# A change to a kernel

A Trainium2 kernel in raw Bass. Each change is traced through the code before it is run; then its result is given, and at the end why.

## The inputs

From the reference program:

~~~python
kernel_name = 'mk_gnn_resnorm_d4_gnn_r32_0a8a3d'
~~~

The reference program's inputs, by name, type and shape:

~~~text
x: float32 [3125, 256]
src: int32 [50000]
dst: int32 [50000]
edge_attr_10: float32 [50000, 10]
edge_attr_4: float32 [50000, 4]
L0_gnn_w_in: float32 [256, 256]
L0_gnn_b_in: float32 [256]
L0_gnn_ln1_g: float32 [2, 256]
L0_gnn_ln1_b: float32 [2, 256]
L0_gnn_ln2_g: float32 [2, 256]
L0_gnn_ln2_b: float32 [2, 256]
L0_gnn_wq: float32 [2, 256, 256]
L0_gnn_bq: float32 [2, 256]
L0_gnn_wk: float32 [2, 256, 256]
L0_gnn_bk: float32 [2, 256]
L0_gnn_wv: float32 [2, 256, 256]
L0_gnn_bv: float32 [2, 256]
L0_gnn_wo: float32 [2, 256, 256]
L0_gnn_bo: float32 [2, 256]
L0_gnn_w1: float32 [2, 256, 1024]
L0_gnn_b1: float32 [2, 1024]
L0_gnn_w2: float32 [2, 1024, 256]
L0_gnn_b2: float32 [2, 256]
L1_gnn_W: float32 [256, 64]
L1_gnn_Wl: float32 [4, 64]
L1_gnn_Wr: float32 [4, 64]
L1_gnn_b: float32 [64]
L2_gnn_W1: float32 [256, 256]
L2_gnn_b1: float32 [256]
L2_gnn_W2: float32 [256, 256]
L2_gnn_b2: float32 [256]
L2_gnn_a: float32 [1]
L3_gnn_w_00_0: float32 [64, 64]
L3_gnn_w_11_0: float32 [64, 64]
L3_gnn_w_01_1: float32 [64, 64]
L3_gnn_w_10_1: float32 [64, 64]
L3_gnn_fc_w1: float32 [10, 64]
L3_gnn_fc_w2: float32 [64, 1]
~~~

## The kernel

This version passes the check below. Parts that the changes do not touch are left out, as marked.

~~~python
import numpy as np
import concourse.bass as bass
from concourse import mybir
F = mybir.dt.float32
I = mybir.dt.int32
BF = mybir.dt.bfloat16
ALU = mybir.AluOpType
ACT = mybir.ActivationFunctionType
AX = mybir.AxisListType.X
NN = 3125
NE = 50000
W = 25
NP = W * 128
C = 391
T = 416
G = T // 4
SB = 26
# ... lines 18 to 24 left out
GATHERS = {"k0": 5, "k1": 5, "l1": 6, "l3": 3}
VRING = 8
EDGE = ("k0", "v0", "k1", "v1", "l1", "l3")
NODES = NP * NP
# ... lines 29 to 31 left out
KG = 98
# ... lines 33 to 38 left out
class Signal:
    def __init__(self, nc, name, **steps):
        self.sem = nc.alloc_semaphore(name)
        self.base, n = {}, 0
        for stage, k in steps.items():
            self.base[stage] = n
            n += k
    def __call__(self, stage, n):
        return self.sem, self.base[stage] + n
class Landed:
    def __init__(self, nc, name):
        self.sem = nc.alloc_semaphore(name)
# ... lines 51 to 68 left out
        self.eng, self.sem, self.n = eng, sem, 0
# ... lines 70 to 77 left out
def program(nc, a, out):
    V, S, P, GP, SY = nc.vector, nc.scalar, nc.tensor, nc.gpsimd, nc.sync
# ... lines 80 to 123 left out
    ident16 = misc(64, dt=BF)
    flag = misc(1, dt=I)
    B = view(o_B, L + 1)
    SC = view(o_S, T, 16)
# ... lines 128 to 132 left out
    OHT = view(o_oht, 3, 256).bitcast(BF)
    OHB16 = view(o_oh, 3, 512)[:, :, 0:256].bitcast(BF)
    bank = [nc.alloc_psum_tensor(f"bank{i}", [128, 512], F) for i in range(8)]
# ... lines 136 to 139 left out
    KEY = view(o_S + 5896, 392)
# ... lines 141 to 162 left out
    after = view(o_oh, T)
# ... lines 164 to 188 left out
    VR = view(o_big, VRING, 4, 256)
# ... lines 190 to 206 left out
    Q3 = view(o_q, W, 2, 132).bitcast(BF)
    QL = view(o_acc, W, 132).bitcast(BF)
    QWA = view(o_wv, 10, 264)
# ... lines 210 to 224 left out
    HT = view(o_acc + 2048, 8, 512)
# ... lines 226 to 264 left out
    VE = dram("VE", [G, 128, 4, 256])
    X1T = dram("X1T", [NP, 72])
    ATT = dram("ATT", [TABLE, 1])
    AT = ATT.rearrange("n o -> (n o)")[0:NODES].rearrange("(s d) -> s d", d=NP)
    AM = dram("AM", [NP, NP])
    KEYS = dram("KEYS", [KG, 512])
    ATTR = dram("ATTR", [R1, 4])
    YT = dram("YT", [NP, 512])
    def flat(t, ncol):
        return t.rearrange("(p c) k -> p (c k)", c=ncol)
    def rows_bc(ap1, n):
        return ap1.rearrange("(o n) -> o n", o=1).to_broadcast([128, n])
    def kview(ap):
        return ap.rearrange("(k p) n -> p k n", p=128)
    def col(ap1):
        return ap1.rearrange("(k p) -> p k", p=128)
    consts_made = Signal(nc, "consts_made", prep=10)
    pool_set = Signal(nc, "pool_set", prep=7)
    fc_clear = Signal(nc, "fc_clear", v1=2)
    zero_made = Signal(nc, "zero_made", prep=1)
    small_in = Signal(nc, "small_in", prep=24)
    small_out = Signal(nc, "small_out", prep=24)
    flag_made = Signal(nc, "flag_made", prep=1)
    hidden_mm = Signal(nc, "hidden_mm", v1=HIDDEN)
    hidden = Signal(nc, "hidden", v1=HIDDEN)
    radial_mm = Signal(nc, "radial_mm", v1=HIDDEN)
    attr_made = Signal(nc, "attr_made", agg1=1)
    edges_made = Signal(nc, "edges_made", rows=1, keys=1, starts=1, places=1, order=1)
    xx_clear = Signal(nc, "xx_clear", s_in=1, ffn1=1)
    bits = dict(s_in=W, qkv0=W, agg0=W, ffn0=W, qkv1=W, agg1=W, ffn1=W, l1=W, a0=W, a1=W, l3=W)
    ready = Signal(nc, "ready", **(bits | dict(s_in=0)))
    turned = Signal(nc, "turned", **bits)
    copied = Signal(nc, "copied", **bits)
    projected = Signal(nc, "projected", **(bits | dict(qkv0=3 * W, qkv1=3 * W)))
    taken = Signal(nc, "taken", **(bits | dict(qkv0=3 * W, qkv1=3 * W, l3=0)))
    q_scaled = Signal(nc, "q_scaled", qkv0=W, qkv1=W)
    self_made = Signal(nc, "self_made", qkv0=W, qkv1=W)
    q_split = Signal(nc, "q_split", qkv0=5, qkv1=5)
    scan_in = Signal(nc, "scan_in", flags=1, w0=1, w1=1)
    scan_turned = Signal(nc, "scan_turned", flags=7, w0=7, w1=7)
    scan_copied = Signal(nc, "scan_copied", flags=7, w0=7, w1=7)
    back_in = Signal(nc, "back_in", flags=1, w0=1, w1=1)
    back_turned = Signal(nc, "back_turned", flags=SB, w0=SB, w1=SB)
    back_read = Signal(nc, "back_read", flags=SB, w0=SB, w1=SB)
    index_made = Signal(nc, "index_made", prep=1, l1=1)
    exp_made = Signal(nc, "exp_made", w0=1, w1=1)
    acc_clear = Signal(nc, "acc_clear", v0=1, v1=1, l1=1, l3=1)
    stats = Signal(nc, "stats", qkv0=1, ffn0=1, qkv1=1, ffn1=1, l1=5, a0=5, l3=5)
    root = Signal(nc, "root", qkv0=1, ffn0=1, qkv1=1, ffn1=1, l1=5, a0=5, l3=5, out=5)
    stats_out = Signal(nc, "stats_out", out=5)
    gathered = Ring(nc, GATHERS)
# ... lines 316 to 325 stand in the diff
    added = Signal(nc, "added", v0=T, v1=T, l1=T, l3=T)
    v_used = Signal(nc, "v_used", agg0=W, agg1=W)
    ff_mm = Signal(nc, "ff_mm", ffn0=56, ffn1=56)
    ff_gelu = Signal(nc, "ff_gelu", ffn0=56, ffn1=56)
    x1_copied = Signal(nc, "x1_copied", l1=W)
    x1_lr = Signal(nc, "x1_lr", l1=W)
    el_made = Signal(nc, "el_made", l1=1)
    logit_mm = Signal(nc, "logit_mm", l1=G)
    logit = Signal(nc, "logit", l1=G)
    logit_exp = Signal(nc, "logit_exp", l1=G)
    elu_in = Signal(nc, "elu_in", a0=5)
    elu_exp = Signal(nc, "elu_exp", a0=5)
    left_used = Signal(nc, "left_used", h1=5 * (W - 1), h2=5 * (W - 1), h3=5 * (W - 1))
    hop_sum = Signal(nc, "hop_sum", **{h: W for h in HOPS})
    hop_out = Signal(nc, "hop_out", **{h: W for h in HOPS})
    block_turned = Signal(nc, "block_turned", h0=10 * W)
    block_copied = Signal(nc, "block_copied", h0=10 * W)
    w11_scaled = Signal(nc, "w11_scaled", l3=1)
    msg_red = Signal(nc, "msg_red", l3=G)
    normal = Signal(nc, "normal", out=5)
    keys_in, fc_in, attr_in, attr_out, attr_back, zeros_out, sw_out = (
        Landed(nc, n) for n in ("keys_in", "fc_in", "attr_in", "attr_out", "attr_back", "zeros_out", "sw_out"))
    emb_in = [Landed(nc, f"emb_in{k}") for k in range(2)]
    xe_in, xx_in, w_landed = Landed(nc, "xe_in"), Landed(nc, "xx_in"), Landed(nc, "w_landed")
    fetched = [Landed(nc, f"fetched{k}") for k in range(4)]
    tables_out = [Landed(nc, f"tables_out{k}") for k in range(2)]
    ordered = [Landed(nc, f"ordered{k}") for k in range(KS)]
    v_kept = [Landed(nc, f"v_kept{k}") for k in range(5)]
    v_read = [Landed(nc, f"v_read{k}") for k in range(VRING)]
    v_in = [Landed(nc, f"v_in{k}") for k in range(4)]
    t3_in = Landed(nc, "t3_in")
    x1_out = [Landed(nc, f"x1_out{k}") for k in range(4)]
    table_clear = Landed(nc, "table_clear")
    counted = [Landed(nc, f"counted{k}") for k in range(4)]
    left_in = [Landed(nc, f"left_in{k}") for k in range(RIGHT)]
    am_out = [Landed(nc, f"am_out{k}") for k in range(4)]
    y_out = [Landed(nc, f"y_out{k}") for k in range(4)]
    fin = Landed(nc, "fin")
    gen_in = Signal(nc, "gen_in", gen=7)
    gen_sums = Signal(nc, "gen_sums", gen=7, keys=1)
    gen_used = Signal(nc, "gen_used", gen=7)
    gen_place = Signal(nc, "gen_place", gen=2, keys=1, counts=1)
    compared = Signal(nc, "compared", gen=KG)
    krow_in = [Landed(nc, f"krow_in{k}") for k in range(3)]
    keys_out, gen_counted = Landed(nc, "keys_out"), [Landed(nc, f"gen_counted{k}") for k in range(4)]
    gen_zeros, gen_back = Landed(nc, "gen_zeros"), Landed(nc, "gen_back")
    gen_put = [Landed(nc, f"gen_put{k}") for k in range(KS)]
    W_LOADS = dict(layer0=14, ffn0=16, layer1=30, ffn1=32, l1=36, l2=41, l3=45)
    def left_read(n):
        h, part, u = n // (5 * W), n // W % 5, n % W
        if h == 0:
            return block_turned("h0", 2 * n + 2)
        return hop_sum(HOPS[h], 5 * part + 5) if u == W - 1 else left_used(HOPS[h], (W - 1) * part + u + 1)
# ... lines 379 to 385 left out
    def sync_engine():
# ... lines 387 to 408 left out
        SY.wait_ge(*edges_made("rows", 1))
# ... lines 410 to 447 left out
        with SY.If_eq(in_order, 0):
            for i in range(G):
                SY.reg_load(rt, e0.bitcast(I)[0:1, 4 * i:4 * i + 4])
                for j in range(4):
                    if fetch_mine("sp", i, j):
                        first = SY.snap(rt[j], min_val=0, max_val=R2 - 128)
                        SY.dma_start(PA[:, 4 * i + j, :], SW[bass.ds(first, 128), :]).then_inc(fetched[i % 2].sem, 16)
# ... lines 455 to 529 left out
        for h, name in enumerate(HOPS):
# ... lines 531 to 533 left out
            for part in range(5):
                for u in range(W):
                    if n >= RIGHT:
                        SY.wait_ge(*left_read(n - RIGHT))
                    SY.dma_start(LEFT[:, n % RIGHT, :],
                                 (AM if h % 2 else AT)[u * 128:(u + 1) * 128,
                                                       640 * part:640 * (part + 1)]).then_inc(left_in[n % RIGHT].sem, 16)
# ... lines 541 to 559 left out
    def pool_engine():
# ... lines 561 to 577 left out
        GP.iota(iota.bitcast(I), [[1, 128]], base=0, channel_multiplier=0).then_inc(consts_made.sem, 1)
        GP.iota(tstart.bitcast(I), [[128, T]], base=0, channel_multiplier=0).then_inc(consts_made.sem, 1)
        GP.iota(t2.bitcast(I), [[1, C]], base=0, channel_multiplier=C).then_inc(consts_made.sem, 1)
        GP.iota(pcol.bitcast(I), [[0, 1]], base=0, channel_multiplier=1).then_inc(consts_made.sem, 1)
# ... lines 582 to 584 left out
        def clear(pieces):
            for k in pieces:
                if k:
                    GP.wait_ge(*table_clear(k))
                part = every[0:NODES].rearrange("(p c) -> p c", p=128)[:, 3200 * k:3200 * (k + 1)]
                GP.dma_start(part.rearrange("p (a b) -> p a b", b=1600),
# ... lines 591 to 598 left out
        with GP.If_eq(in_order, 0):
            for i in range(G):
                GP.reg_load(rt, e0.bitcast(I)[0:1, 4 * i:4 * i + 4])
                for j in range(4):
                    if fetch_mine("pool", i, j):
                        first = GP.snap(rt[j], min_val=0, max_val=R2 - 128)
                        GP.dma_start(PA[:, 4 * i + j, :], SW[bass.ds(first, 128), :]).then_inc(fetched[2 + i % 2].sem, 16)
# ... lines 606 to 609 left out
        def scatter(targets, source, index, cols, sems, done):
            for c in cols:
# ... lines 612 to 615 left out
                GP.indirect_dma_start(
                    out=targets[k], out_offset=bass.IndirectOffsetOnAxis(ap=index[:, c:c + 1], axis=0),
# ... lines 618 to 622 left out
        with GP.If_ne(unsorted, 0):
# ... lines 624 to 627 left out
            for c in range(C):
                k = c % KS
                GP.wait_ge(*gen_put[k](len(range(k, C, KS)) + len(range(k, c, KS))))
                GP.indirect_dma_start(
                    out=tg2[k], out_offset=bass.IndirectOffsetOnAxis(ap=posi[:, c:c + 1], axis=0),
# ... lines 633 to 635 left out
            for g in range(KG):
# ... lines 637 to 639 left out
                for k in range(4):
                    c = g + KG * k
                    if c < C:
                        GP.indirect_dma_start(
                            out=ATT, out_offset=bass.IndirectOffsetOnAxis(ap=ALONE[:, c:c + 1], axis=0),
# ... lines 645 to 647 left out
        def gather(name, i, table, width, idx, ring_o):
            n = GATHERS[name]
            ring = view(ring_o, n, 4, width)
            for k in range(4):
                GP.indirect_dma_start(
                    out=ring[:, i % n, k, :], out_offset=None, in_=table,
                    in_offset=bass.IndirectOffsetOnAxis(ap=idx[:, 4 * i + k:4 * i + k + 1], axis=0)
                ).then_inc(gathered.sem(name, i), 16)
        GP.wait_ge(*index_made("prep", 1))
        for l in LAYERS:
# ... lines 658 to 666 left out
            if l == 0:
                GP.wait_ge(*zeros_out(4))
                GP.wait_ge(*edges_made("order", 1))
                for c in range(C):
# ... lines 671 to 673 left out
                    GP.indirect_dma_start(
                        out=tg3[k], out_offset=bass.IndirectOffsetOnAxis(ap=poss[:, c:c + 1], axis=0),
                        in_=code[:, c:c + 2], in_offset=None, bounds_check=R2 + 127,
                        compute_op=ALU.add).then_inc(ordered[k].sem, 16)
            else:
                GP.wait_ge(*edges_made("places", 1))
                GP.wait_ge(*table_clear(PIECES + 1))
                for g in range(KG):
                    for k in range(4):
                        c = g + KG * k
                        if c < C:
                            if g:
                                GP.wait_ge(*counted[k](g))
                            GP.indirect_dma_start(
                                out=ATT, out_offset=bass.IndirectOffsetOnAxis(ap=PLACE[:, c:c + 1], axis=0),
# ... lines 689 to 699 left out
        for c in range(T):
            GP.indirect_dma_start(
                out=PA[:, c, 2:6], out_offset=None, in_=ATTR,
                in_offset=bass.IndirectOffsetOnAxis(ap=PA[:, c, 0:1].bitcast(I), axis=0), bounds_check=R1 - 1,
# ... lines 704 to 712 left out
    def vector_engine():
# ... lines 714 to 727 left out
        d.then(V.tensor_copy(ident16, ident))
# ... lines 729 to 737 left out
        V.wait_ge(*edges_made("rows", 1))
# ... lines 739 to 919 left out
        def load_and_project(l):
# ... lines 921 to 927 left out
            def split(w0, w1_):
                q_ = QWA[:, w0 % 10:w0 % 10 + 5, :]
                V.wait_ge(*self_made(name, w1_))
                d.then(V.tensor_copy(Q3[:, w0:w1_, 0, :], q_))
                d.then(V.tensor_tensor(q_, q_, Q3[:, w0:w1_, 0, :], ALU.subtract))
                d.then(V.tensor_copy(Q3[:, w0:w1_, 1, :], q_))
                V.tensor_tensor(QL[:, w0:w1_, :], q_, Q3[:, w0:w1_, 1, :], ALU.subtract).then_inc(q_split.sem, 1)
            def finish(w):
# ... lines 936 to 939 left out
                for k, bb in enumerate((bq, bk_, bv)):
# ... lines 941 to 1006 left out
        def add_to_windows(name, i, width, wi, banks):
            ws = windows_of(V, regs, wi, i)
            for k in range(4):
# ... lines 1010 to 1015 left out
                dst = ACC[:, bass.ds(ws[k], 1), 0:width]
# ... lines 1017 to 1023 left out
                ask(V.tensor_tensor_scan(dv, st, sp, NEG, ALU.add, ALU.max))
                d.then(V.tensor_copy(rowE, bank[4][0:1, 0:128]))
                row = rowAb if back else rowA
                hb = "p (b h) -> p b h"
                re_, rr_, rc_ = rowE.rearrange(hb, h=8), row.rearrange(hb, h=8), rowC.rearrange(hb, h=8)
                hx = rowH.rearrange("p (k h b) -> p k h b", k=3, h=8)
                d.then(V.tensor_copy(hx[:, 0], rr_.rearrange("p b h -> p h b")))
                d.then(V.memset(hx[:, 0, :, 15:16] if back else hx[:, 0, :, 0:1], NEG))
                d.then(V.tensor_copy(hx[:, 1], re_.rearrange("p b h -> p h b")))
                f_ = [rowH[:, k * 128:(k + 1) * 128] for k in range(3)]
                if back:
                    f_ = [x[:, ::-1] for x in f_]
                d.then(V.tensor_tensor_scan(f_[2], f_[0], f_[1], NEG, ALU.add, ALU.max))
                hv = hx[:, 2].rearrange("p h b -> p b h")
                if back:
                    d.then(V.tensor_copy(rc_[:, 0:15], hv[:, 1:16]))
                    ask(V.memset(rc_[:, 15:16], NEG))
                else:
                    d.then(V.tensor_copy(rc_[:, 1:16], hv[:, 0:15]))
                    ask(V.memset(rc_[:, 0:1], NEG))
                d.then(V.tensor_copy(ccol, bank[4][:, 256:257]))
                d.then(V.tensor_tensor_scan(dv, st, sp, ccol, ALU.add, ALU.max))
        def source_place(i):
            b = i // 4
            d.settle()
            if i == 0:
                d.mark(V.memset(posw, 0.0))
            if b == W:
                if i == 4 * W:
                    padded_rows(poss, posw, kw, tw, twi, float(R2)).then_inc(edges_made.sem, 1)
                    V.wait_ge(*edges_made("order", 1))
            elif i % 4 == 0:
                d.mark(V.tensor_scalar(of_bucket, kw, float(b), None, ALU.is_equal))
            elif i % 4 == 1:
                d.mark(V.tensor_tensor_scan(rank, of_bucket, of_bucket, 0.0, ALU.add, ALU.max))
            elif i % 4 == 2:
                d.mark(V.scalar_tensor_tensor(rank, rank, offw[:, b:b + 1], of_bucket, ALU.add, ALU.mult))
            else:
                d.mark(V.tensor_tensor(posw, posw, rank, ALU.add))
        for l in LAYERS:
            if l == 1:
                load_and_project(1)
            name = f"k{l}"
            def k_onehot(i):
                if i >= 3:
                    V.wait_ge(*onehot_mm(name, i - 2))
                make_onehot(name, i, OHB16[:, i % 3, :], locd)
            if l == 1:
                V.wait_ge(*summed("v0", G))
            for i in range(3):
                k_onehot(i)
# ... lines 1075 to 1086 stand in the diff
                    k_onehot(i + 3)
                if l == 0:
# ... lines 1089 to 1095 stand in the diff
            V.tensor_tensor(FB, FB, BB, ALU.max).then_inc(back_in.sem, 1)
            for j in range(SB):
                V.wait_ge(*back_turned(wn, j + 1))
                s_ = SC.rearrange("p (b j) k -> p j b k", j=SB)[:, j]
                pv = bank[j % 4][:, 0:128].rearrange("p (b h) -> p b h", h=8)
                d.mark(V.tensor_tensor(s_[:, :, 0:8], s_[:, :, 0:8], pv, ALU.subtract))
                V.tensor_tensor(s_[:, :, 8:16], s_[:, :, 8:16], pv, ALU.subtract).then_inc(back_read.sem, 1)
            V.wait_ge(*exp_made(wn, 1))
            d.mark(V.tensor_tensor(SC[:, :, 8:16], SC[:, :, 8:16], FL.unsqueeze(2).to_broadcast([128, T, 8]), ALU.mult))
            d.settle()
            if l == 1:
                V.memset(fc1[0:20, :], 0.0).then_inc(fc_clear.sem, 1)
                V.memset(fc2, 0.0).then_inc(fc_clear.sem, 1)
            V.memset(ACC, 0.0).then_inc(acc_clear.sem, 1)
            V.wait_ge(*acc_clear(name, 1))
            def v_onehot(i):
                if i >= 3:
                    V.wait_ge(*summed(name, i - 2))
                make_onehot(name, i, OH[:, i % 3, :], locd)
            v_onehot(0)
            for it in range(G + 1):
                if it < G:
                    V.wait_ge(*v_read[it % VRING](l * len(range(it % VRING, G, VRING)) + it // VRING + 1))
                    if it >= 2:
                        V.wait_ge(*summed(name, it - 1))
                    rows = VR[:, it % VRING]
                    if it < 2:
                        d.mark(V.memset(WV4[it][:, :, 272:273], 1.0))
                    V.tensor_tensor(WV4[it % 2][:, :, 0:256].rearrange("p k (h d) -> p k h d", d=32),
                                    rows.rearrange("p k (h d) -> p k h d", d=32),
                                    SC[:, 4 * it:4 * it + 4, 0:8].unsqueeze(3).to_broadcast([128, 4, 8, 32]),
                                    ALU.mult).then_inc(weighed.sem, 1)
                if it >= 1:
                    add_to_windows(name, it - 1, 273, wd_i, v_banks(l, it - 1))
                if it + 1 < G:
                    v_onehot(it + 1)
            V.wait_ge(*added(name, T))
            if l == 1:
                cst = float(1.0 / np.sqrt(128.0) * 1.679177 / 8.0 / 4.0)
                V.wait_ge(*radial_mm("v1", HIDDEN))
                d.then(V.tensor_scalar(rr, bank[7][:, 0:C], cst, None, ALU.mult))
                V.wait_ge(*attr_in(1))
                V.tensor_tensor(at4, at4, rr.unsqueeze(2).to_broadcast([128, C, 4]), ALU.mult).then_inc(attr_made.sem, 1)
            name = f"agg{l}"
            hd = "p (h d) -> p h d"
            d.mark(V.tensor_scalar(IN_DEG, ACC[:, :, 272], 1.0, None, ALU.max))
            d.then(V.tensor_tensor(RZ, ACC[:, :, 256:264], ACC[:, :, 264:272], ALU.add))
            d.mark(V.reciprocal(IN_DEG, IN_DEG))
            d.then(V.tensor_scalar(RZ, RZ, 1e-30, None, ALU.max))
            d.then(V.reciprocal(RZ, RZ))
            d.then(V.tensor_tensor(H, H, bo.unsqueeze(1).to_broadcast([128, W, 256]), ALU.add))
# ... lines 1147 to 1190 left out
        def norm_windows(name, part):
            ws_ = range(5 * part, 5 * part + 5)
# ... lines 1193 to 1201 left out
            V.wait_ge(*rt_(name, part + 1))
# ... lines 1203 to 1224 left out
        def end0(part):
            hs = H[:, 5 * part:5 * part + 5]
            d.then(V.tensor_tensor(hs, hs, XX1[:, 5 * part:5 * part + 5], ALU.add))
            yield from norm_windows("l1", part)
# ... lines 1229 to 1269 left out
        for it in range(G + 4):
            i = it - 1
            if 0 <= i < G:
                rows = view(o_ring, 6, 4, 72)[:, i % 6]
# ... lines 1274 to 1280 left out
                d.then(V.tensor_tensor(z3, z3, rows[:, :, 64:68], ALU.add))
                V.scalar_tensor_tensor(z, z, 0.2, z, ALU.mult, ALU.max).then_inc(logit.sem, 1)
            i = it - 2
            if 0 <= i < G:
                rows = view(o_ring, 6, 4, 72)[:, i % 6]
# ... lines 1286 to 1291 left out
                for k in range(4):
                    ins = V.tensor_tensor(WV4[i % 2][:, k, 0:256].rearrange("p (h d) -> p h d", h=4),
                                          rows[:, k, 0:64].unsqueeze(1).to_broadcast([128, 4, 64]),
# ... lines 1295 to 1307 left out
        def end1(part):
            w0, w1_ = 5 * part, 5 * part + 5
            t = TA[:, part % 2]
# ... lines 1311 to 1323 left out
            V.wait_ge(*elu_exp("a0", part + 1))
            d.then(V.scalar_tensor_tensor(H[:, w0:w1_], t, -1.0, H[:, w0:w1_], ALU.add, ALU.add))
            yield from norm_windows("a0", part)
# ... lines 1327 to 1340 left out
        def end2(part, r):
            w0, w1_ = 5 * part, 5 * part + 5
# ... lines 1343 to 1346 left out
            ins = prelu(hx, PT[:, part % 2])
            if r == 0:
                ins.then_inc(ready.sem, 5)
            else:
                d.then(ins)
                d.then(V.tensor_tensor(H[:, w0:w1_], H[:, w0:w1_], hx, ALU.add))
                yield from norm_windows("l3", part)
# ... lines 1354 to 1356 left out
        for r in range(2):
# ... lines 1358 to 1364 left out
            get = Ahead(lambda part, r=r: end2(part, r))
# ... lines 1366 to 1401 left out
        for part in range(5):
            w0, w1_ = 5 * part, 5 * part + 5
# ... lines 1404 to 1407 left out
            for _ in norm_windows("out", part):
                pass
    def scalar_engine():
        def copy_turned(name, w, cols):
            S.wait_ge(*turned(name, w + 1))
            if w >= 2:
                S.wait_ge(*projected(name, w - 1))
            S.activation(XT[:, w % 2, 0:cols], bank[w % 2][:, 0:cols], ACT.Copy).then_inc(copied.sem, 1)
        S.wait_ge(*xx_clear("s_in", 1))
        S.dma_start(XX[:, 6:24, :], a["x"][768:3072, :].rearrange("(w p) f -> p w f", p=128)).then_inc(xx_in.sem, 16)
        S.dma_start(XX[0:NN - 3072, 24, :], a["x"][3072:NN, :]).then_inc(xx_in.sem, 16)
        for w in range(W):
            copy_turned("s_in", w, 256)
        def roots(name, part, st_=None):
            S.wait_ge(*(st_ or stats)(name, part + 1))
            w0, w1_ = (0, W) if name[:3] in ("qkv", "ffn") else (5 * part, 5 * part + 5)
            S.activation(RS[:, w0:w1_], MS.rearrange("p (w k) -> p w k", k=2)[:, w0:w1_, 1], ACT.Sqrt,
                         bias=EP).then_inc(root.sem, 1)
        def load_and_project(l):
            name = f"qkv{l}"
            scale = float(1.0 / np.sqrt(32.0))
            roots(name, 0)
            S.wait_ge(*w_landed(W_LOADS[f"layer{l}"]))
            for w in range(W + 1):
                if w < W:
                    S.wait_ge(*turned(name, w + 1))
                    if w >= 2:
                        S.wait_ge(*projected(name, 3 * (w - 2) + 3))
                    for k in range(2):
                        ins = S.activation(XT[:, w % 2, k * 128:(k + 1) * 128], bank[w % 2][:, k * 128:(k + 1) * 128],
                                           ACT.Identity, scale=gb[:, 0, k:k + 1], bias=gb[:, 1, k:k + 1])
                    ins.then_inc(copied.sem, 1)
                if w >= 1:
                    u = w - 1
                    o = OUTB[:, u % 2, :]
                    S.wait_ge(*taken(name, 3 * u + 1))
                    if u // 5 >= 2:
                        S.wait_ge(*q_split(name, u // 5 - 1))
                    S.activation(QWA[:, u % 10, 0:256], o[:, 0:256], ACT.Copy, scale=scale).then_inc(q_scaled.sem, 1)
                    if l == 0:
                        S.wait_ge(*self_made(name, u + 1))
                        S.dma_start(KVT[u * 128:(u + 1) * 128, :], o[:, 256:768]).then_inc(tables_out[u % 2].sem, 16)
        def copy_scan(name, dst):
            for g in range(7):
                q = 4 * g
                n = min(4, SB - q)
                S.wait_ge(*scan_turned(name, g + 1))
                S.activation(dst[:, q * 128:(q + n) * 128], bank[g % 4][:, 0:n * 128], ACT.Copy).then_inc(scan_copied.sem, 1)
        def copy_onehot(name, i):
            S.wait_ge(*onehot_mm(name, i + 1))
            if i >= 3:
# ... lines 1459 to 1465 stand in the diff
        for l in LAYERS:
            if l == 1:
# ... lines 1468 to 1480 stand in the diff
            name = f"v{l}"
            S.wait_ge(*acc_clear(name, 1))
            S.wait_ge(*v_kept[4]((l + 1) * len(range(4, G, 5))))
            for i in range(G):
                if i >= 2:
                    S.wait_ge(*summed(name, i - 1))
                S.activation(WV4[i % 2][:, :, 256:272], SC[:, 4 * i:4 * i + 4, :], ACT.Copy).then_inc(weights_in.sem, 1)
                if l == 1 and i < HIDDEN:
                    S.wait_ge(*hidden_mm("v1", i + 1))
                    if i >= 3:
                        S.wait_ge(*radial_mm("v1", i - 2))
                    S.activation(hid[:, i % 3, :], bank[6][:, 256 * (i % 2):256 * (i % 2) + 256], ACT.Silu,
                                 scale=float(np.float32(1) / np.float32(np.sqrt(10.0)))).then_inc(hidden.sem, 1)
            for w in range(W):
                copy_turned(f"agg{l}", w, 256)
            name = f"ffn{l}"
            roots(name, 0)
            def copy_normed(gr):
                for w in range(gr * 4, min(gr * 4 + 4, W)):
                    S.wait_ge(*turned(name, w + 1))
                    for k in range(2):
                        ins = S.activation(XT4[:, gr % 2, k, (w % 4) * 128:(w % 4) * 128 + 128],
                                           bank[w % 2][:, k * 128:(k + 1) * 128], ACT.Identity,
                                           scale=gb[:, 2, k:k + 1], bias=gb[:, 3, k:k + 1])
                    ins.then_inc(copied.sem, 1)
            copy_normed(0)
            for gr in range(7):
                n = len(range(gr * 4, min(gr * 4 + 4, W))) * 128
                for j in range(8):
                    S.wait_ge(*ff_mm(name, 8 * gr + j + 1))
                    if gr:
                        S.wait_ge(*projected(name, 4 * gr))
                    S.activation(HT[:, j, 0:n], bank[2 + j % 4][:, 0:n], ACT.Gelu, bias=b1c[:, j:j + 1]).then_inc(ff_gelu.sem, 1)
                if gr < 6:
                    copy_normed(gr + 1)
        def steps(name, at_root, w):
            if w == 0:
                if name == "a0":
                    elu(0)
                roots(name, 0)
            if name == "a0" and w % 5 == 1 and w // 5 + 1 < 5:
                elu(w // 5 + 1)
            if w % 5 == at_root and w // 5 + 1 < 5:
                roots(name, w // 5 + 1)
        def elu(part):
            S.wait_ge(*elu_in("a0", part + 1))
            t = TA[:, part % 2]
            S.activation(t, t, ACT.Exp).then_inc(elu_exp.sem, 1)
        for w in range(W):
            if w == 1:
                S.wait_ge(*index_made("l1", 1))
# ... lines 1532 to 1536 left out
        copy_onehot("l1", 0)
        for it in range(G + 4):
            if it + 1 < G:
                copy_onehot("l1", it + 1)
# ... lines 1541 to 1548 left out
            if 0 <= i < G:
# ... lines 1550 to 1552 left out
                S.activation(WV4[i % 2][:, :, 256:260], E4[:, i % 3, :].rearrange("p (k h) -> p k h", h=4),
                             ACT.Copy).then_inc(weights_in.sem, 1)
        for r in range(2):
# ... lines 1556 to 1563 left out
            if r == 0:
                for n in range(10 * W):
# ... lines 1566 to 1569 left out
                    S.activation(AMT[:, n % 4, 0:nb, :], bank[5 + n % 3][:, 0:128 * nb].rearrange("p (b s) -> p b s", s=128),
                                 ACT.Copy).then_inc(block_copied.sem, 1)
# ... lines 1572 to 1574 left out
        for w in range(W + 1):
            if w < W:
# ... lines 1577 to 1580 left out
                S.activation(XT3[0:64, w % 2, :], bank[w % 2][0:64, :], ACT.Copy).then_inc(copied.sem, 1)
            if w >= 1:
# ... lines 1583 to 1586 left out
                S.activation(YB[:, u % 4, :], bank[2 + u % 2][:, :], ACT.Copy).then_inc(y_copied.sem, 1)
        S.wait_ge(*acc_clear("l3", 1))
        S.wait_ge(*attr_back(T))
        for i in range(G):
# ... lines 1591 to 1596 left out
            for k in range(4):
                S.activation(MSG[:, j, k, :].rearrange("p (m o) -> p m o", m=4), r_[:, k, :, 0, :], ACT.Copy,
                             scale=cc[:, k, 0:1])
            for k in (2, 3):
                for m_ in range(3):
                    ins = S.activation(M1[:, j, k, m_ * 64:(m_ + 1) * 64], r_[:, k, 0, 1, :], ACT.Copy,
                                       scale=cc[:, k, 1 + m_:2 + m_])
            ins.then_inc(weights_in.sem, 1)
        for part in range(5):
            roots("out", part, stats_out)
    def v_banks(l, i):
        return [(4 * i + k) % (6 if l else 8) for k in range(4)]
    def x1_copy(w):
# ... lines 1610 to 1612 left out
        S.activation(X1c[0:64, w % 4, :], bank[2 + w % 2][0:64, 128:256], ACT.Copy).then_inc(x1_copied.sem, 1)
    def table_copy(r, w):
        S.wait_ge(*projected(f"a{r}", w + 1))
        S.activation(XS[:, w, :], bank[2 + w % 2][:, 0:256], ACT.Copy).then_inc(taken.sem, 1)
    def blocks(n):
        part, u = n // 2 // W, n // 2 % W
        return 5 * part + 3 * (n % 2), 3 - n % 2, u
    def tensor_engine():
# ... lines 1621 to 1629 left out
        def window_starts(shift):
# ... lines 1631 to 1634 left out
            mm = P.matmul(bank[4][:, 0:T], ones[0:24, :], after[0:24, :], start=True, stop=True)
            if shift:
                mm = P.matmul(bank[3][:, 0:T], shifts[0:24, :], after[0:24, :], start=True, stop=True)
            mm.then_inc(small_out.sem, 1)
# ... lines 1639 to 1642 left out
        with P.If_ne(unsorted, 0):
            for k, b0 in enumerate([*range(0, 128, 25), 0]):
# ... lines 1645 to 1652 left out
            for k in range(4):
                mm = P.transpose(bank[5][0:KG, 128 * k:128 * (k + 1)], KEY[:, KG * k:KG * (k + 1)], ident)
            mm.then_inc(gen_sums.sem, 1)
        P.end_ifs()
        def proj(xt, wt, cols, b_):
            for k in range(2):
                mm = P.matmul(b_[:, 0:cols], xt[:, k * 128:(k + 1) * 128], wt[:, k, :], start=(k == 0), stop=(k == 1))
            return mm
        def turn(name, w, src, b_):
            for k in range(2):
                mm = P.transpose(b_[:, k * 128:(k + 1) * 128], src[:, k * 128:(k + 1) * 128], ident)
            mm.then_inc(turned.sem, 1)
# ... lines 1665 to 1678 left out
        def load_and_project(l):
# ... lines 1680 to 1685 left out
            for w in range(W + 1):
                if w >= 1:
                    u = w - 1
                    P.wait_ge(*copied(name, u + 1))
                    for k, wt in enumerate((wq, wk, wv)):
# ... lines 1691 to 1698 left out
        def to_scan(name, src):
            P.wait_ge(*scan_in(name, 1))
            for g in range(7):
# ... lines 1702 to 1705 left out
                for k in range(n):
                    mm = P.transpose(bank[g % 4][:, k * 128:(k + 1) * 128], src[:, (q + k) * 128:(q + k + 1) * 128], ident)
                mm.then_inc(scan_turned.sem, 1)
# ... lines 1709 to 1713 left out
                P.transpose(bank[j % 4][:, 0:128], src[:, j * 128:(j + 1) * 128], ident).then_inc(back_turned.sem, 1)
        P.wait_ge(*taken("s_in", W))
        answer()
        P.matmul(bank[3][:, 0:25], tri, cnt[:, 0:25], start=True, stop=True)
        P.matmul(bank[4][:, 0:25], ones, cnt[:, 0:25], start=True, stop=True).then_inc(small_out.sem, 1)
        window_starts(False)
        load_and_project(0)
        to_scan("flags", view(o_S, L))
        P.wait_ge(*scan_copied("flags", 7))
        P.matmul(bank[4][:, 0:1], sh_f, DS[:, L - 1:L], start=True, stop=True).then_inc(small_out.sem, 1)
        answer()
        P.matmul(bank[4][:, 0:1], sh_b, B[:, 0:1], start=True, stop=True).then_inc(small_out.sem, 1)
        from_scan("flags", B)
        P.transpose(bank[4][0:1, 0:128], anyf, ident)
        P.transpose(bank[4][0:1, 128:256], anyb, ident).then_inc(small_out.sem, 1)
        regs = [P.alloc_register(f"w{j}_pe") for j in range(4)]
        def turn_onehot(name, i, src, idn):
            P.wait_ge(*onehot(name, i + 1))
            if i >= 2:
                P.wait_ge(*onehot_t(name, i - 1))
            for k in range(4):
                o_, i_ = bank[i % 2][:, k * 128:(k + 1) * 128], src[:, k * 128:(k + 1) * 128]
                mm = P.matmul(o_, i_, idn, start=True, stop=True) if idn is ident16 else P.transpose(o_, i_, idn)
            mm.then_inc(onehot_mm.sem, 1)
        def add_up(name, i, oh, rhs, banks):
            P.wait_ge(*onehot(name, i + 1))
            for k in range(4):
                before = 4 * i + k - (6 if name == "v1" else 8)
                if before >= 0:
                    P.wait_ge(*added(name, before + 1))
                r = rhs(k)
                mm = P.matmul(bank[banks[k]][:, 0:r.shape[-1]], oh[:, k * 128:(k + 1) * 128], r,
                              start=True, stop=True)
            mm.then_inc(summed.sem, 1)
        def radial(i):
            if i < HIDDEN:
                if i >= 2:
                    P.wait_ge(*hidden("v1", i - 1))
                P.wait_ge(*emb_in[(i // 6) % 2](i // 12 + 1))
                P.matmul(bank[6][:, 256 * (i % 2):256 * (i % 2) + 256], fc1[0:20, :],
                         emb[(i // 6) % 2][0:20, (i % 6) * 256:(i % 6) * 256 + 256],
                         start=True, stop=True).then_inc(hidden_mm.sem, 1)
            if 1 <= i <= HIDDEN:
                P.wait_ge(*hidden("v1", i))
                for k in range(2):
                    c_ = 4 * (i - 1) + 2 * k
                    mm = P.matmul(bank[7][:, c_:c_ + 2], hid[:, (i - 1) % 3, k * 128:k * 128 + 128], fc2, start=True, stop=True)
                mm.then_inc(radial_mm.sem, 1)
        for l in LAYERS:
            if l == 1:
# ... lines 1764 to 1785 stand in the diff
                end = BB[:, 0:1] if back else FB[:, L - 1:L]
                P.transpose(bank[4][0:1, 0:128], end, ident).then_inc(small_out.sem, 1)
                answer()
                P.matmul(bank[4][:, 256:257], rowC, ones[0:1, 0:1], start=True, stop=True).then_inc(small_out.sem, 1)
            from_scan(f"w{l}", FB)
            name = f"v{l}"
            P.wait_ge(*acc_clear(name, 1))
            if l == 1:
                P.wait_ge(*fc_in(4))
            for i in range(G):
                P.wait_ge(*weighed(name, i + 1))
                P.wait_ge(*weights_in(name, i + 1))
                add_up(name, i, OH[:, i % 3, :], lambda k: WV4[i % 2][:, k, 0:273], v_banks(l, i))
                if l == 1:
                    radial(i)
            if l == 1:
                radial(G)
            name = f"agg{l}"
            P.wait_ge(*added(f"v{l}", T))
            for w in range(W + 1):
                if w >= 1:
                    u = w - 1
                    P.wait_ge(*copied(name, u + 1))
                    if u >= 2:
                        P.wait_ge(*taken(name, u - 1))
                    proj(XT[:, u % 2, :], wo, 256, bank[2 + u % 2]).then_inc(projected.sem, 1)
                if w < W:
                    P.wait_ge(*ready(name, w + 1))
                    if w >= 2:
                        P.wait_ge(*copied(name, w - 1))
                    turn(name, w, XN[:, w % 2, :], bank[w % 2])
            P.wait_ge(*taken(name, W))
            name = f"ffn{l}"
            P.wait_ge(*w_landed(W_LOADS[name]))
            def turn_normed(gr):
                for w in range(gr * 4, min(gr * 4 + 4, W)):
                    P.wait_ge(*ready(name, w + 1))
                    if w >= 2:
                        P.wait_ge(*copied(name, w - 1))
                    turn(name, w, XN8[:, w % 8, :], bank[w % 2])
            turn_normed(0)
            for gr in range(7):
                ws_ = range(gr * 4, min(gr * 4 + 4, W))
                n = len(ws_) * 128
                P.wait_ge(*copied(name, ws_[-1] + 1))
                for j in range(8):
                    if 8 * gr + j >= 4:
                        P.wait_ge(*ff_gelu(name, 8 * gr + j - 3))
                    for k in range(2):
                        mm = P.matmul(bank[2 + j % 4][:, 0:n], w1[:, k, j * 128:(j + 1) * 128], XT4[:, gr % 2, k, 0:n],
                                      start=(k == 0), stop=(k == 1))
                    mm.then_inc(ff_mm.sem, 1)
                if gr < 6:
                    turn_normed(gr + 1)
                for w in ws_:
                    if w >= 2:
                        P.wait_ge(*taken(name, w - 1))
                    for j in range(8):
                        P.wait_ge(*ff_gelu(name, 8 * gr + j + 1))
                        mm = P.matmul(bank[6 + w % 2][:, 0:256], HT[:, j, (w % 4) * 128:(w % 4) * 128 + 128], w2[:, j, :],
                                      start=(j == 0), stop=(j == 7))
                    mm.then_inc(projected.sem, 1)
        P.wait_ge(*w_landed(W_LOADS["l1"]))
        P.wait_ge(*taken("ffn1", W))
        def x1_project(w):
# ... lines 1851 to 1856 left out
            for k in range(2):
                mm = P.matmul(bkk[0:64, 128:256], W1_[:, k, :], xt[:, k * 128:(k + 1) * 128], start=(k == 0), stop=(k == 1))
            mm.then_inc(projected.sem, 1)
# ... lines 1860 to 1871 left out
        turn_onehot("l1", 0, OH8[:, 0, :], ident)
        for it in range(G + 4):
            if it + 1 < G:
                turn_onehot("l1", it + 1, OH8[:, (it + 1) % 8, :], ident)
            i = it
            if i < G:
                ws = windows_of(P, regs, ws_i, i)
# ... lines 1879 to 1881 left out
                for k in range(4):
                    mm = P.matmul(bank[2 + i % 2][:, 12 * k:12 * k + 12], OHT[:, i % 3, k * 128:(k + 1) * 128],
                                  EL3[:, bass.ds(ws[k], 1), :, :], start=True, stop=True)
                mm.then_inc(logit_mm.sem, 1)
            i = it - 3
            if 0 <= i < G:
                P.wait_ge(*weighed("l1", i + 1))
                P.wait_ge(*weights_in("l1", i + 1))
                for k in range(4):
                    if i >= 1:
                        P.wait_ge(*added("l1", 4 * (i - 1) + k + 1))
                    mm = P.matmul(bank[4 + k][:, 0:261], OH8[:, i % 8, k * 128:(k + 1) * 128], WV4[i % 2][:, k, 0:261],
                                  start=True, stop=True)
                    if k % 2:
                        mm.then_inc(summed.sem, 1)
        def hop(h):
# ... lines 1898 to 1901 left out
            for part in range(5):
                for u in range(W):
                    left = LEFT[:, n % RIGHT, :]
                    P.wait_ge(*left_in[n % RIGHT](n // RIGHT + 1))
                    for j in range(5):
                        if u == 0 and part:
                            P.wait_ge(*hop_out(name, 5 * part - 4 + j))
                        mm = P.matmul(bank[j][:, 0:256], left[:, 128 * j:128 * (j + 1)], right[:, u, :],
                                      start=(u == 0), stop=(u == W - 1))
                        if u == W - 1:
                            mm.then_inc(hop_sum.sem, 1)
                        elif h and j == 4:
                            mm.then_inc(left_used.sem, 1)
                    if h == 0:
                        for t in (2 * n, 2 * n + 1):
# ... lines 1917 to 1919 left out
                            for k in range(nb):
                                c = 128 * (b0 - 5 * part + k)
                                mm = P.transpose(bank[5 + t % 3][:, 128 * k:128 * (k + 1)], left[:, c:c + 128], ident)
                            mm.then_inc(block_turned.sem, 1)
# ... lines 1924 to 1945 left out
        for w in range(W + 1):
            if w < W:
# ... lines 1948 to 1950 left out
                for k in range(4):
                    src = H[:, w, 0:64] if k == 0 else H[:, w, 64:256].rearrange("p (i m) -> p m i", m=3)[:, k - 1]
                    mm = P.transpose(bank[w % 2][0:64, k * 128:(k + 1) * 128], src, ident)
                mm.then_inc(turned.sem, 1)
            if w >= 1:
# ... lines 1956 to 1959 left out
                for k in range(4):
                    mm = P.matmul(bank[2 + u % 2][:, k * 128:(k + 1) * 128], XT3[0:64, u % 2, k * 128:(k + 1) * 128],
                                  (W0 if k == 0 else W1c)[0:64, :], start=True, stop=True)
                mm.then_inc(projected.sem, 1)
        P.wait_ge(*acc_clear("l3", 1))
        P.wait_ge(*y_copied("l3", W))
        for i in range(G):
# ... lines 1967 to 1970 left out
            for k in range(4):
                b_ = bank[4 * j + k]
# ... lines 1973 to 1975 left out
                P.matmul(b_[:, 0:256], o_, MSG[:, j, k, :], start=True, stop=False, skip_group_check=True)
                P.matmul(b_[:, 64:256], o_, M1[:, j, k, :], start=False, stop=False, skip_group_check=True)
                mm = P.matmul(b_[:, 0:64], o_, M3[:, j, k, :], start=False, stop=True, skip_group_check=True)
            mm.then_inc(summed.sem, 1)
# ... lines 1980 to 2017 left out
~~~

## The check

Each version is built for the chip and then run in the instruction-level simulator with its race detector on. The run must end, and the outputs must be finite and agree with the reference within bounds. A version can fail by a data race, a semaphore race, a deadlock, NaN or inf, wrong values, a read of memory that it has not written, or a refusal by the build. The simulator fills memory that was never written with NaN and refuses most reads of bytes that still belong to an earlier tile.

## Change 1, to the kernel above

~~~diff
--- before.py
+++ after.py
@@ -316,10 +316,10 @@
     onehot = Signal(nc, "onehot", **{k: G for k in EDGE})
     onehot_mm = Signal(nc, "onehot_mm", k0=G, k1=G, l1=G)
     onehot_t = Signal(nc, "onehot_t", k0=G, k1=G, l1=G)
-    q_edge = Signal(nc, "q_edge", k0=2 * G, k1=2 * G)
-    qk = Signal(nc, "qk", k0=T, k1=T)
+    q_edge = Signal(nc, "q_edge", k0=G, k1=G)
+    qk = Signal(nc, "qk", k0=2 * G, k1=2 * G)
     scored = Signal(nc, "scored", k0=G, k1=G)
-    self_edge = Signal(nc, "self_edge", k0=T, k1=T)
+    self_edge = Signal(nc, "self_edge", k0=G, k1=G)
     weighed = Signal(nc, "weighed", v0=G, v1=G, l1=G, l3=G)
     weights_in = Signal(nc, "weights_in", v0=G, v1=G, l1=G, l3=G)
     summed = Signal(nc, "summed", v0=G, v1=G, l1=2 * G, l3=G)
@@ -1075,12 +1075,12 @@
             for i in range(G):
                 rows = KV[:, i % 5, :, 0:256]
                 V.wait_ge(*gathered(name, i))
-                for k in range(4):
-                    if k % 2 == 0:
-                        V.wait_ge(*q_edge(name, 2 * i + k // 2 + 1))
-                    V.tensor_tensor(rows[:, k, :], rows[:, k, :], bank[2 + (4 * i + k) % 6][:, 0:256],
+                V.wait_ge(*q_edge(name, i + 1))
+                for h in range(2):
+                    two = rows[:, 2 * h:2 * h + 2, :]
+                    V.tensor_tensor(two, two, bank[2 + (2 * i + h) % 5].rearrange("p (k f) -> p k f", k=2),
                                     ALU.mult).then_inc(qk.sem, 1)
-                V.wait_ge(*qk(name, 4 * i + 4))
+                V.wait_ge(*qk(name, 2 * i + 2))
                 V.tensor_reduce(SC[:, 4 * i:4 * i + 4, 0:8], rows.rearrange("p k (h d) -> p k h d", d=32), AX,
                                 ALU.add).then_inc(scored.sem, 1)
                 if i + 3 < G:
@@ -1089,7 +1089,7 @@
                     source_place(i)
             wn, name = f"w{l}", f"v{l}"
             V.wait_ge(*scored(f"k{l}", G))
-            V.wait_ge(*self_edge(f"k{l}", T))
+            V.wait_ge(*self_edge(f"k{l}", G))
             V.tensor_tensor(SP8, blocked(SC[:, :, 0:8]), blocked(SC[:, :, 8:16]), ALU.max).then_inc(scan_in.sem, 1)
             V.wait_ge(*scan_copied(wn, 7))
             segment_max()
@@ -1459,7 +1459,7 @@
                 if name == "l1":
                     S.wait_ge(*logit_mm(name, i - 2))
                 else:
-                    S.wait_ge(*q_edge(name, 2 * (i - 2)))
+                    S.wait_ge(*q_edge(name, i - 2))
             S.activation(OHT[:, i % 3, :], bank[i % 2][:, :], ACT.Copy).then_inc(onehot_t.sem, 1)
         load_and_project(0)
         copy_scan("flags", DS)
@@ -1468,13 +1468,14 @@
                 load_and_project(1)
             name = f"k{l}"
             copy_onehot(name, 0)
+            copy_onehot(name, 1)
             for i in range(G):
-                if i + 1 < G:
-                    copy_onehot(name, i + 1)
-                for k in range(4):
-                    S.wait_ge(*qk(name, 4 * i + k + 1))
-                    S.activation(SC[:, 4 * i + k, 8:16], bank[2 + (4 * i + k) % 6][:, 256:264],
-                                 ACT.Copy).then_inc(self_edge.sem, 1)
+                if i + 2 < G:
+                    copy_onehot(name, i + 2)
+                S.wait_ge(*q_edge(name, i + 1))
+                S.activation(SC[:, 4 * i:4 * i + 4, 8:16],
+                             bank[7][:, 32 * (i % 16):32 * (i % 16) + 32].rearrange("p (k h) -> p k h", k=4),
+                             ACT.Copy).then_inc(self_edge.sem, 1)
             copy_scan(f"w{l}", SPs)
             S.wait_ge(*back_read(f"w{l}", SB))
             S.activation(SC, SC, ACT.Exp).then_inc(exp_made.sem, 1)
@@ -1764,22 +1765,28 @@
                 load_and_project(1)
             name = f"k{l}"
             P.wait_ge(*q_split(f"qkv{l}", 5))
-            turn_onehot(name, 0, OHB16[:, 0, :], ident16)
+            for i in range(2):
+                turn_onehot(name, i, OHB16[:, i, :], ident16)
             for i in range(G):
-                if i + 1 < G:
-                    turn_onehot(name, i + 1, OHB16[:, (i + 1) % 3, :], ident16)
+                if i + 2 < G:
+                    turn_onehot(name, i + 2, OHB16[:, (i + 2) % 3, :], ident16)
                 ws = windows_of(P, regs, wd_i, i)
                 P.wait_ge(*onehot_t(name, i + 1))
+                if i >= 16:
+                    P.wait_ge(*self_edge(name, i - 15))
                 for k in range(4):
-                    b_ = bank[2 + (4 * i + k) % 6]
-                    if 4 * i + k >= 6:
-                        P.wait_ge(*self_edge(name, 4 * i + k - 5))
+                    pair = 2 * i + k // 2
+                    if k % 2 == 0 and pair >= 5:
+                        P.wait_ge(*qk(name, pair - 4))
                     lhs = OHT[:, i % 3, k * 128:(k + 1) * 128]
-                    P.matmul(b_[:, 0:264], lhs, Q3[:, bass.ds(ws[k], 1), 0, :], start=True, stop=False)
-                    P.matmul(b_[:, 0:264], lhs, Q3[:, bass.ds(ws[k], 1), 1, :], start=False, stop=False)
-                    mm = P.matmul(b_[:, 0:264], lhs, QL[:, bass.ds(ws[k], 1), :], start=False, stop=True)
-                    if k % 2:
-                        mm.then_inc(q_edge.sem, 1)
+                    q_ = bank[2 + pair % 5][:, 256 * (k % 2):256 * (k % 2) + 256]
+                    s_ = bank[7][:, 32 * (i % 16) + 8 * k:32 * (i % 16) + 8 * k + 8]
+                    w_ = bass.ds(ws[k], 1)
+                    for n, part in enumerate((Q3[:, w_, 0, :], Q3[:, w_, 1, :], QL[:, w_, :])):
+                        P.matmul(q_, lhs, part[:, :, 0:256], start=(n == 0), stop=(n == 2), skip_group_check=True)
+                    for n, part in enumerate((Q3[:, w_, 0, :], Q3[:, w_, 1, :], QL[:, w_, :])):
+                        mm = P.matmul(s_, lhs, part[:, :, 256:264], start=(n == 0), stop=(n == 2), skip_group_check=True)
+                mm.then_inc(q_edge.sem, 1)
             to_scan(f"w{l}", view(o_q, L))
             for back in range(2):
                 answer()
~~~

### Trace

1. The diff, hunk by hunk.
 - Signals: `q_edge` goes from 2G to G per layer, `qk` from T to 2G, `self_edge` from T to G. T = 416, G = 104.
 - Vector loop: one `q_edge(name, i + 1)` wait, two multiplies over [128,2,256] from banks `2 + (2 * i + h) % 5`, then a self wait `qk(name, 2 * i + 2)`.
 - Vector end: `self_edge(..., G)`.
 - Scalar `copy_onehot`: `q_edge(name, i - 2)`, guarding an OHT slot.
 - Scalar loop: copies run two ahead. One [128,4,8] activation reads `bank[7]` columns 32*(i%16) and waits on `q_edge` instead of `qk`.
 - Tensor loop: turns run two ahead. q goes to banks 2..6 in halves and self scores go to bank 7. There are six matmuls per k and one `q_edge` increment per tile.

2. Counts. The tensor loop increments `q_edge` once after k=3, giving 104 = G. Vector increments `qk` twice per tile, giving 208 = 2G. Scalar increments `self_edge` once per tile, giving 104 = G. Layer 1's base follows from `base`, so `q_edge("k1", 1)` is 105. The vector's end wait asks for G and receives it. Some lines remain left out (658 to 666 among them); whether they name these signals cannot be seen.

3. Can a q bank be overwritten before Vector reads it? Pair p uses bank 2 + p%5.
 - i=0: pairs 0, 1 use banks 2, 3. i=1: pairs 2, 3 use 4, 5. i=2: pair 4 uses 6; pair 5 uses 2 and waits `qk(name, 1)`, which is pair 0 read.
 - i=50: pair 100 uses bank 2 and waits qk 96, so pairs 0..95 are read; 95 was the last user of bank 2.
 - i=103: pair 207 uses bank 4 and waits 203, so pairs 0..202 are read; 202 was the last user.
 - Vector reads `2 + (2 * i + h) % 5`, the same pair. Both halves are complete at its `q_edge`, because the Trainium skill's tensor-engine page has matmuls finishing in program order. `P.wait_ge(*qk(name, pair - 4))` closes this.

4. Do the accumulation groups disturb each other? For k=0 three matmuls go to q columns 0:256 and three to bank 7, then k=1 starts on columns 256:512. That start clears the whole bank's bits, but not its data, and the first half's group has already ended. In bank 7 the groups of 8 columns run one after another, each finished before the next start. The q group and the s group lie in different banks. So all three parts are added in every group. Each output stays within 512 fp32 columns, and the highest bank 7 slice is 32*15+24+8 = 512.

5. Shapes. `part[:, :, 0:256]` is [128,1,256] and `part[:, :, 256:264]` is [128,1,8], bf16 starting 512 bytes into the row. The earlier rhs was [128,1,264] against a two-dimensional output of 264 columns, so the form stays and only the width is cut. Each vector multiply has one PSUM input and one SBUF input, which VectorE allows. The scalar source is 32 contiguous fp32 columns and its destination is SBUF.

6. OHT slots. Copy i, for i >= 3, waits `q_edge(name, i - 2)`, meaning tiles 0..i-3 are done; tile i-3 was the last reader of slot i%3. Copy 3 waits 1, copy 53 waits 51, copy 103 waits 101. `S.wait_ge(*q_edge(name, i - 2))` closes it.

7. Turn banks and OHB16. Turn i waits `onehot_t(name, i - 1)`, so copy i-2 has left bank i%2. Vector's one-hot j waits `onehot_mm(name, j - 2)`, so turn j-3 has left slot j%3. Turns 0, 1, 2 precede tile 0, and Vector makes one-hots 0, 1, 2 before its own loop.

8. Does running two ahead close a cycle?
 - At tile i the tensor engine turns i+2, which needs one-hot i+2, made at the end of vector tile i-1. That needs `q_edge` i (tile i-1, already done) and `onehot_mm` i (already done).
 - It also needs `onehot_t` i+1, which is copy i, made in scalar trip i-2 or before the loop. That copy needs turn i and `q_edge` i-2, both earlier on the tensor queue.
 - Scalar trip i: copy i+2 needs turn i+2, issued before tile i; then it waits for tile i itself.
 - First trip: turn 2 waits `onehot_t` 1, which is copy 0, and that needs only turn 0.
 - Last trips: 102 and 103 turn nothing and copy nothing. No cycle forms.

9. Bank 7 slot reuse. Tile 16 writes columns 0:32 after `self_edge` 1, tile 60 waits 45, tile 103 waits 88. Each time tile i-16 has been read. By bytes the reuse is ordered.

10. By bank, may the tensor engine write bank 7 while Scalar reads another slot of it? Scalar reads tile i-1 after `q_edge` i. Tile i is held by turn i+2, which waits for one-hot i+2, made after vector tile i-1's multiplies and its 1024-element reduce. No semaphore leads from the scalar read of tile i-1 to the tensor write of tile i. The Trainium skill's PSUM page warns that such a pair collides on the chip even at disjoint columns, and tells authors to guard by bank and quadrant. So this is a real weakness.

11. How near do the two come in time? In a middle trip both Vector and Scalar start from `q_edge` i. Scalar's read covers 32 columns, and its copy i+1 needed only turn i+1 and the earlier `q_edge` i-1. Vector's 512 + 512 + 1024 elements plus a one-hot must finish before the tensor engine passes turn i+2. The scalar read is therefore normally long over. In trips 102 and 103 no turn intervenes, but window registers and three 256-column q matmuls come before the first bank 7 write. At 2.4 GHz those matmuls are about 0.32 microseconds; a short PSUM activation is about 172 + 32 cycles, or 0.17 microseconds. An overlap is possible but not shown. No byte is shared.

12. SC ordering. Scalar now writes SC columns 8:16 without waiting on `qk`. Vector's reduce writes columns 0:8, which are disjoint. The first scalar write follows `q_edge` 1, which follows one-hot 0, issued by Vector after its earlier work; in layer 1 it also follows `summed("v0", G)`. The later vector read of 8:16 waits `self_edge` G.

13. Leaving the loop. `to_scan` waits `scan_in`, which Vector raises after `scored` G and `self_edge` G. Every read of banks 2..7 is over before the scan or value stages write there. On entering, `q_split(..., 5)` and the first one-hot wait stand before the first bank 7 write; earlier bank 7 users in the projection are partly left out.

14. Weighing. Counts, slots, groups, shapes and waits agree, and no cycle appears. The riskiest new access is the bank 7 write beside a scalar read of another slot. By bytes it closes at `P.wait_ge(*self_edge(name, i - 15))`. By bank it lacks a semaphore, and a detector that orders accesses by whole banks would report a race there. With disjoint bytes and the timing of step 11, a pass is the more likely result, with a bank conflict as the main danger.

Verdict before the run: it passes the check (chance of passing: 62 in 100).

### Result

The version failed with a data race.

~~~text
PsumBankConflict: PSUM bank conflict (core 0): PE WRITE(bank7) and the earlier Activation READ(bank7) both use PSUM bank 7, partitions 0-31, and nothing orders them: the earlier instruction is Activation instruction #139 and engine PE is only synchronized with Activation instructions through #137.
Prior Instruction I-51768 : ACT Activation wait:S[q_edge]>=1 out=[dt.float32@arena_set+10448:[[53200, 128], [16, 4], [1, 8]]] in=[dt.float32@bank7_set:[[512, 128], [1, 32]], 0, 1, 0] func=ActivationFunctionType.Copy  update:S[self_edge]++1
Current Instruction I-59347 :  PE Matmult out=[dt.float32@bank7_set+32:[[512, 128], [1, 8]]] in=[dt.bfloat16@arena_set:R[PE_tmp_59345][[106400, 128], [1, 8]], dt.bfloat16@arena_set+101856:[[106400, 128], [1, 128]]] start_tensor_calc=True stop_tensor_calc=False tile_size=(128, 128) tile_position=(0, 0) 
~~~

## Trying a fix

Step 10 found this fault. Activation #139 is the scalar copy of tile 0; the PE write at `bank7_set+32` is tile 1, k=0; #137 is copy 1, reached through `onehot_t`. Every bank 7 write needs the preceding tile's `self_edge`, from tile 1 on.

~~~diff
--- before.py
+++ after.py
@@ -1773,6 +1773,6 @@
                 ws = windows_of(P, regs, wd_i, i)
                 P.wait_ge(*onehot_t(name, i + 1))
-                if i >= 16:
-                    P.wait_ge(*self_edge(name, i - 15))
+                if i >= 1:
+                    P.wait_ge(*self_edge(name, i))
                 for k in range(4):
                     pair = 2 * i + k // 2
~~~

Tile i now writes bank 7 only after tiles 0 to i-1 have been copied out, which also covers slot reuse. No cycle forms: scalar trip i-1 needs turn i+1 and `q_edge` i, both earlier on the tensor queue. The last wait asks for 103 of 104 increments. Remaining risks are a fault hidden behind the first, such as early SC writes over bytes that left-out lines use, or the matmul groups; these seem small. Chance of passing: 86 in 100.

The patched version passed the check.

The pass confirms that `self_edge(name, i)` before tile i's matmuls orders the bank 7 accesses in the simulator; the patched version was not run on a chip. The patch cures the fault and keeps the pairing, the merged copy and the two-ahead turns. It gives up the overlap of tile i's q matmuls, which never touch bank 7, with the scalar copy of tile i-1. The same wait just before the k=0 matmuls into `s_` would keep that overlap for k=0's three q matmuls only, since those of k=1 to 3 stand behind it; that placement was not run.

## Why change 1 failed

The rule, from the message and the Trainium skill's PSUM page: two engines on one bank and quadrant must be ordered, even at disjoint columns. Before the change, self columns 256:264 shared the q bank, and `self_edge(name, 4 * i + k - 5)` held PE until that whole bank was read. The PSUM page says an overlap on a chip raises an error and corrupts reads. Whether these two would overlap there is not run.

The trace in hindsight. Step 10 had the cause: "No semaphore leads from the scalar read of tile i-1 to the tensor write of tile i." Step 11 then weighed durations ("normally long over"), and step 14 called a pass more likely because the bytes are disjoint. That let elapsed time and separate columns stand in for order. The PSUM page, cited in step 10, says to guard by bank and quadrant, and the check lists a race detector, which needs order and not likelihood.

Tile 1 was enough to decide it: PE's latest wait on Scalar is `onehot_t(name, 2)`, for copy 1, and the read of tile 0 stands after copy 2 on Scalar's queue. The counts that bear on the other waits hold on recount: pair reuse in step 3, OHT slots in step 6 and the absence of a cycle in step 8. The patched version changed only the bank 7 wait and passed, so no second fault stood behind it for this check.

To carry over. When a change packs several tiles' results into slots of one PSUM bank, check that any two accesses by different engines to that bank and quadrant, reads as well as writes, are ordered, and not just those to the same slot. An unordered pair found there decides the forecast, whatever the estimated timing.
